# A change to a kernel

A Trainium2 kernel in Tile for eight cores. Each change is traced through the code before it is run; then its result is given, and at the end why.

## The inputs

From the reference program:

~~~python
kernel_name = 'mk_decoder_preln_d1_seqx_r4_0e44dd'
~~~

The reference program's inputs, by name, type and shape, before any split over the cores:

~~~text
x: bfloat16 [4, 512, 256]
ctx_768: bfloat16 [4, 512, 192]
L0_attn_Wq: bfloat16 [256, 256]
L0_attn_Wk: bfloat16 [256, 256]
L0_attn_Wv: bfloat16 [256, 256]
L0_attn_Wo: bfloat16 [256, 256]
L0_attn_bo: bfloat16 [256]
L0_xattn_Wq: bfloat16 [256, 256]
L0_xattn_bq: bfloat16 [256]
L0_xattn_Wkv: bfloat16 [192, 512]
L0_xattn_bkv: bfloat16 [512]
L0_xattn_Wo: bfloat16 [256, 256]
L0_xattn_bo: bfloat16 [256]
L0_ffn_gate_weight: bfloat16 [8, 256]
L0_ffn_ln_gamma: bfloat16 [256]
L0_ffn_ln_beta: bfloat16 [256]
L0_ffn_wi: bfloat16 [8, 256, 1024]
L0_ffn_wo: bfloat16 [8, 1024, 256]
L0_ffn_conf_w1: bfloat16 [128, 256]
L0_ffn_conf_b1: bfloat16 [128]
L0_ffn_conf_w2: bfloat16 [1, 128]
L0_ffn_conf_b2: bfloat16 [1]
L0_ffn_comp_w: bfloat16 [1, 256]
L0_ffn_comp_b: bfloat16 [1]
~~~

## The kernel

This version passes the check below. Parts that the changes do not touch are left out, as marked.

~~~python
import numpy as np
import ml_dtypes
import concourse.bass as bass
import concourse.tile as tile
from concourse import mybir
BF = mybir.dt.bfloat16
F32 = mybir.dt.float32
F16 = mybir.dt.float16
I32 = mybir.dt.int32
U32 = mybir.dt.uint32
ALU = mybir.AluOpType
ACTF = mybir.ActivationFunctionType
AX = mybir.AxisListType
NH = 16
EPS = 1e-5
NB = 11
ALLC = [list(range(8))]
def input_shard_spec():
    return {
        "x": (("core_a", "core_b"), None, None),
        "ctx_768": (("core_a", "core_b"), None, None),
    }
def host_tables():
# ... lines 24 to 54 left out
    e8 = np.tile(np.arange(8)[None, :], (128, 1))
    tc0 = np.concatenate(
        [np.eye(128), tri, np.ones((128, 128)), mh, 8.0 - e8, np.tile(np.arange(160)[None, :], (128, 1))], axis=1
# ... lines 58 to 65 left out
def kernel(tc, ins, outs):
# ... lines 67 to 78 left out
    ):
        cache = {}
        marks = {}
        def t(name, shape, dt=BF):
            if name not in cache:
                cache[name] = sb.tile(shape, dt, name=name)
            return cache[name]
        def psc(shape=(128, 1024), dt=F32):
            return ps.tile(list(shape), dt, name="sc", tag="sc")
        def pm(shape, dt=F32):
            return ps.tile(shape, dt, name="m", tag="m")
        def po(shape, dt=F32):
            return ps.tile(shape, dt, name="o", tag="o")
# ... lines 92 to 96 left out
        c0 = t("c0", [128, 560])
# ... lines 98 to 102 left out
        ident, tri, ones = c0[:, 0:128], c0[:, 128:256], c0[:, 256:384]
# ... lines 104 to 118 left out
        cx = t("cx", [128, 4, 256])
# ... lines 120 to 161 left out
        V = t("V", [128, 4, NH, 17])
# ... lines 163 to 167 left out
        mhf = t("mhf", [128, 8], F32)
        def swap_weights(i, cp_):
            s4 = wqkv[:, i].rearrange("p k (a two) -> p k a two", two=2)
            d4 = wsw[:, i].rearrange("p k (a two) -> p k a two", two=2)
            cp_(d4[:, :, :, 0], s4[:, :, :, 1])
            cp_(d4[:, :, :, 1], s4[:, :, :, 0])
        def mask8(eng, dst, src, hs=range(8)):
            h0, h1 = hs[0], hs[-1] + 1
            if eng == "v":
                n = h1 - h0
                nc.vector.tensor_tensor(
                    out=dst[:, h0:h1],
                    in0=src[:, None, :].to_broadcast([128, n, 128]),
                    in1=mh[:, h0:h1, None].to_broadcast([128, n, 128]),
                    op=ALU.mult,
                )
                return
            for h in hs:
                if eng == "s":
                    nc.scalar.activation(dst[:, h], src, ACTF.Copy, scale=mhf[:, h : h + 1])
                else:
                    nc.gpsimd.tensor_scalar(
                        out=dst[:, h], in0=src, scalar1=mhf[:, h : h + 1], scalar2=1.0, op0=ALU.mult, op1=ALU.mult
                    )
        xnT = t("xnT", [128, 2, 4, 2, 64])
        QTm = t("QTm", [128, 2, 2, 8, 128])
        Q2m = t("Q2m", [128, 2, 2, 8, 128])
        KT = t("KT", [128, 2, 512])
        K2T = t("K2T", [128, 2, 512])
        xq = t("xq", [128, 2, 2, 128])
        xn = t("xn", [128, 2, 2, 256])
        qr = t("qr", [128, 2, 2, 128])
        def rsqrt(o, v, eps=EPS):
            if eps:
                nc.gpsimd.tensor_scalar(out=o, in0=v, scalar1=eps, scalar2=1.0, op0=ALU.add, op1=ALU.mult)
                v = o
            marks["pow"] = nc.gpsimd.tensor_tensor(out=o, in0=v, in1=mhalf[:, 0 : o.shape[1]], op=ALU.pow)
        def s1_stats(u):
            st = t(f"st1{u}", [128, 2, 6], F32)
            mv = t(f"mv1{u}", [128, 2, 2], F32)
            for i in range(2):
                nc.vector.bn_stats(out=st[:, i], in_=xs[:, u, i])
            for i in range(2):
                nc.vector.bn_aggr(out=mv[:, i], in_=st[:, i])
            rs = t(f"rs1{u}", [128, 2], F32)
            nc.scalar.activation(rs[:], mv[:, :, 1], ACTF.Ln, bias=epsb[:, 0:1])
            nc.scalar.activation(rs[:], rs[:], ACTF.Exp, scale=-0.5)
            return mv, rs
        def s1_norm(u, mv, rs):
            for i in range(2):
                marks["xn"] = nc.vector.tensor_scalar(
                    out=xn[:, u, i], in0=xs[:, u, i], scalar1=mv[:, i, 0:1], scalar2=rs[:, i : i + 1], op0=ALU.subtract, op1=ALU.mult
                )
        def s1_transpose(u):
            sp = po([128, 2, 128])
            for k in range(2):
                for i in range(2):
                    nc.tensor.matmul(sp[:, k], lhsT=xn[:, u, i, k * 128 : (k + 1) * 128], rhs=sel[:, i], start=(i == 0), stop=(i == 1))
            nc.scalar.copy(xq[:, u], sp[:])
            for i in range(2):
                pt = pm([128, 2, 128], BF)
                for k in range(2):
                    nc.tensor.transpose(pt[:, k], xn[:, u, i, k * 128 : (k + 1) * 128], ident)
                nc.scalar.copy(xnT[:, :, 2 * u : 2 * u + 2, i, :], pt[:].rearrange("p k (a j) -> p k a j", a=2))
        def s1_qproj(u):
            qp = po([128, 2, 2, 128])
            for ct in range(2):
                for s in range(2):
                    w = wqkv[:, 0] if s == 0 else wsw[:, 0]
                    for k in range(2):
                        nc.tensor.matmul(
                            qp[:, ct, s], lhsT=w[:, k, ct * 128 : (ct + 1) * 128], rhs=xq[:, u, k], start=(k == 0), stop=(k == 1)
                        )
            return qp
        def s1_qrope(u, qp):
            tq = wk.tile([128, 2, 2, 128], BF, name="tq")
            nc.vector.tensor_tensor(
                out=tq[:], in0=qp[:], in1=tabq[:, u, None].to_broadcast([128, 2, 2, 128]), op=ALU.mult
            )
            nc.vector.tensor_tensor(out=qr[:, u], in0=tq[:, :, 0], in1=tq[:, :, 1], op=ALU.add)
        def s1_kproj(u, ct, kp):
            for s in range(2):
                w = wqkv[:, 1] if s == 0 else wsw[:, 1]
                for k in range(2):
                    nc.tensor.matmul(
                        kp[:, s],
                        lhsT=w[:, k, ct * 128 : (ct + 1) * 128],
                        rhs=xnT[:, k, 2 * u : 2 * u + 2],
                        start=(k == 0),
                        stop=(k == 1),
                    )
        def s1_krope(u, ct, kp, via_act=False):
            if via_act:
                kr = wk.tile([128, 2, 256], BF, name="kr", bufs=1)
                nc.scalar.copy(kr[:], kp)
                kp = kr[:]
            tk = wk.tile([128, 2, 256], BF, name="tk")
            nc.vector.tensor_tensor(out=tk[:], in0=kp, in1=tabk[:, u], op=ALU.mult)
            nc.vector.tensor_tensor(out=KT[:, ct, 256 * u : 256 * u + 256], in0=tk[:, 0], in1=tk[:, 1], op=ALU.add)
        def s1_v(u):
            vp = pm([128, 2, 256])
            for j in range(2):
                for k in range(2):
                    nc.tensor.matmul(vp[:, j], lhsT=xnT[:, k, 2 * u + j], rhs=wqkv[:, 2, k], start=(k == 0), stop=(k == 1))
            nc.scalar.copy(V[:, 2 * u : 2 * u + 2, :, 0:16], vp[:].rearrange("p j (h d) -> p j h d", d=16))
        def g_kv1():
            for ct in range(2):
                ks = pm([128, 2, 256])
                s1_kproj(1, ct, ks)
                s1_krope(1, ct, ks[:])
                yield
            s1_v(1)
# ... lines 280 to 283 left out
        def make_chunks(a, u):
            if a == 0:
                kts = [[0]] if u == 0 else [[0, 1], [2]]
                cs = [[(ct, kt, 0)] for g in kts for ct in range(2) for kt in g]
                cs.append([(0, 2 * u + 1, 64), (1, 2 * u + 1, 64)])
            else:
                cs = [[(ct, kt, 0)] for ct in range(2) for kt in range(4)]
            ph = {"a": a, "u": u, "total": sum(len(c) for c in cs) * 8, "n": 0, "O": None}
            return [(ph, c, i == len(cs) - 1) for i, c in enumerate(cs)]
        def scores(chunk):
            ph, c, _ = chunk
            a, u = ph["a"], ph["u"]
            sc = psc()
            n = 0
            for ct, kt, q0 in c:
                w = 128 - q0
                K, Q = (KT, QTm) if a == 0 else (K2T, Q2m)
                hw = 512 // w
                for h0 in range(0, 8, hw):
                    hn = min(8, hw)
                    nc.tensor.matmul(
                        sc[:, n : n + hn * w],
                        lhsT=K[:, ct, kt * 128 : (kt + 1) * 128],
                        rhs=Q[:, u, ct, h0 : h0 + hn, q0:128],
                        start=True,
                        stop=q0 == 0,
                    )
                    if q0:
                        nc.tensor.matmul(
                            sc[:, n : n + hn * w],
                            lhsT=ident,
                            rhs=mneg[:, None, :].to_broadcast([128, hn, w]),
                            start=False,
                            stop=True,
                        )
                    n += hn * w
            return sc
        def expo(chunk, sc):
            ph, c, _ = chunk
            u = ph["u"]
            if c[0][2] == 0:
                P = Pb[:, pcount[0] % 4]
                pcount[0] += 1
                last_exp[0] = nc.scalar.activation(P.rearrange("p h q -> p (h q)"), sc[:], ACTF.Exp, scale=0.25)
                return [P], (P[:, :, 0:64] if ph["a"] == 0 and c[0][1] == 2 * u else None)
            P = Ph[u]
            v = P[:].rearrange("p c h q -> p (c h) q")[:, :, 64:128]
            nc.scalar.activation(v, sc[:].rearrange("p (c q) -> p c q", q=64), ACTF.Exp, scale=0.25)
            return [P[:, 0], P[:, 1]], None
        def cut(v):
            if v is not None:
                n = v.shape[1]
                nc.vector.tensor_tensor(out=v, in0=v, in1=mdiag[:, None, :].to_broadcast([128, n, 64]), op=ALU.mult)
        def pv(chunk, Ps):
            ph, c, _ = chunk
            if ph["O"] is None:
                ph["O"] = po([128, NH, 17])
            Vt = V if ph["a"] == 0 else V2
            for (ct, kt, q0), P in zip(c, Ps):
                for h in range(8):
                    ph["n"] += 1
                    nc.tensor.matmul(
                        ph["O"][:, ct * 8 + h, :],
                        lhsT=P[:, h, :],
                        rhs=Vt[:, kt, ct * 8 + h, :],
                        start=ph["n"] == 1,
                        stop=ph["n"] == ph["total"],
                        skip_group_check=True,
                    )
        def attention(chunks, sides):
            active = []
            done = StopIteration
            scs = {0: scores(chunks[0])}
            s1_second_q()
            scs[1] = scores(chunks[1])
            held = []
            for i, c in enumerate(chunks):
                Ps, v = expo(c, scs[i])
                cut(v)
                if i == 9:
                    pv(c, Ps)
                    held += [10, 11]
                elif c[2] or i == 16:
                    pv(c, Ps)
                if i + 2 < len(chunks) and i not in (8, 9):
                    scs[i + 2] = scores(chunks[i + 2])
                active += [f() for f in sides.get(i, [])]
                active = [g for g in active if next(g, done) is not done]
                if i != 9 and not (c[2] or i == 16):
                    pv(c, Ps)
                for j in held:
                    scs[j] = scores(chunks[j])
                held = []
            for g in active:
                run(g)
        def run(g):
            for _ in g:
                pass
        def attn_slow(a, u, mbt):
            O = po([128, NH, 17])
            Vt = V if a == 0 else V2
            for hd in range(NH):
                ct, h = hd // 8, hd % 8
                sp = pm([128, 512])
                if a == 0:
                    nc.tensor.matmul(sp[:], lhsT=QTm[:, u, ct, h, :], rhs=KT[:, ct, :], start=True, stop=True)
                else:
                    nc.tensor.matmul(sp[:], lhsT=Q2m[:, u, ct, h, :], rhs=K2T[:, ct, :], start=True, stop=True)
                ss = wk.tile([128, 512], F32, name="ss", bufs=1)
                if a == 0:
                    nc.vector.tensor_tensor(out=ss[:], in0=sp[:], in1=mbt[:, u, :], op=ALU.add)
                else:
                    nc.vector.tensor_copy(ss[:], sp[:])
                mx = wk.tile([128, 1], F32, name="mx", bufs=1)
# ... lines 398 to 400 left out
                nc.scalar.activation(pp, ss[:], ACTF.Exp, scale=0.25, bias=mx[:])
                tp = pm([128, 4, 128], BF)
                for kt in range(4):
                    nc.tensor.transpose(tp[:, kt], pp[:, kt * 128 : (kt + 1) * 128], ident)
                pT = xnT[:, 1].rearrange("p a b j -> p a (b j)")
                nc.vector.tensor_copy(pT, tp[:])
                for kt in range(4):
                    nc.tensor.matmul(O[:, hd, :], lhsT=pT[:, kt], rhs=Vt[:, kt, hd, :], start=(kt == 0), stop=(kt == 3))
            return O
        def g_norm(a, u, getO, wo_i, res_in, res_out):
            if a == 1:
                nc.gpsimd.tensor_tensor(out=x2b[:, u], in0=x2[:, u], in1=bo2[:], op=ALU.add)
            O = getO()
            rc = rcs[:, a, u]
            nc.vector.reciprocal(rc, O[:, :, 16])
            cxh = wk.tile([128, NH, 16], BF, name="cxh")
            marks["cxh"] = nc.vector.tensor_tensor(
                out=cxh[:], in0=O[:, :, 0:16], in1=rc[:, :, None].to_broadcast([128, NH, 16]), op=ALU.mult
            )
            yield
            pt = pm([128, 2, 128], BF)
            cf2 = cxh[:].rearrange("p h d -> p (h d)")
            for k in range(2):
                nc.tensor.transpose(pt[:, k], cf2[:, k * 128 : (k + 1) * 128], ident)
            cT = wk.tile([128, 2, 128], BF, name="cT")
            nc.vector.tensor_copy(cT[:], pt[:])
            yield
            yp = pm([128, 256])
            for k in range(2):
                nc.tensor.matmul(yp[:], lhsT=cT[:, k], rhs=w3[:, wo_i, k], start=(k == 0), stop=(k == 1))
# ... lines 431 to 434 left out
        xb = t("xb", [128, 2, 256], F32)
        colT = t("colT", [128, 26], F32)
        bo2 = t("bo2", [128, 256], F32)
        bmh = t("bmh", [128, 2, 8], F32)
        def g_q2(u):
            st = t(f"st2{u}", [128, 6], F32)
            mv = t(f"mv2{u}", [128, 2], F32)
            nc.vector.bn_stats(out=st[:], in_=x2[:, u])
            nc.vector.bn_aggr(out=mv[:], in_=st[:])
            rs = t(f"rs2{u}", [128, 1], F32)
            rsqrt(rs[:], mv[:, 1:2])
            xc = wk.tile([128, 256], BF, name="xc", bufs=1)
            nc.vector.tensor_scalar(out=xc[:], in0=x2[:, u], scalar1=mv[:, 0:1], scalar2=None, op0=ALU.subtract)
            yield
            yield
            pt = pm([128, 2, 128], BF)
            for k in range(2):
                nc.tensor.transpose(pt[:, k], xc[:, k * 128 : (k + 1) * 128], ident)
            xT = wk.tile([128, 2, 128], BF, name="xT")
            nc.vector.tensor_copy(xT[:], pt[:])
            dr = wk.tile([128, 128], BF, name="dr", bufs=1)
            nc.vector.tensor_scalar(out=dr[:], in0=ident, scalar1=rs[:, 0:1], scalar2=None, op0=ALU.mult)
            yield
            qp = pm([128, 3, 128])
            for ct in range(2):
                for k in range(2):
                    nc.tensor.matmul(
                        qp[:, ct], lhsT=w3[:, 1, k, ct * 128 : (ct + 1) * 128], rhs=xT[:, k], start=(k == 0), stop=(k == 1)
                    )
            nc.tensor.matmul(qp[:, 2], lhsT=ones, rhs=dr[:], start=True, stop=True)
            R = wk.tile([128, 128], F32, name="R", bufs=1)
            nc.scalar.copy(R[:], qp[:, 2])
            q2 = wk.tile([128, 2, 128], BF, name="q2")
            def mask(eng, ct, h0, h1):
                bq, dst = colT[:, 4 + ct : 5 + ct], Q2m[:, u, ct]
                if eng == "v":
                    n = h1 - h0
                    nc.vector.scalar_tensor_tensor(
                        out=dst[:, h0:h1],
                        in0=q2[:, ct, None, :].to_broadcast([128, n, 128]),
                        scalar=bq,
                        in1=mh[:, h0:h1, None].to_broadcast([128, n, 128]),
                        op0=ALU.add,
                        op1=ALU.mult,
                    )
                    return
                for h in range(h0, h1):
                    if eng == "s":
                        nc.scalar.activation(
                            dst[:, h], q2[:, ct], ACTF.Identity, scale=mhf[:, h : h + 1], bias=bmh[:, ct, h : h + 1]
                        )
                    else:
                        nc.gpsimd.tensor_scalar(
                            out=dst[:, h], in0=q2[:, ct], scalar1=bq, scalar2=mhf[:, h : h + 1], op0=ALU.add, op1=ALU.mult
                        )
            nc.vector.tensor_tensor(out=q2[:, 0], in0=qp[:, 0], in1=R[:], op=ALU.mult)
            if u == 0:
                mask("v", 0, 0, 4)
                mask("g", 0, 4, 6)
                mask("s", 0, 6, 8)
            else:
                mask("v", 0, 0, 6)
                mask("g", 0, 6, 8)
            nc.vector.tensor_tensor(out=q2[:, 1], in0=qp[:, 1], in1=R[:], op=ALU.mult)
            mask("g", 1, 4, 8)
            mask("v", 1, 0, 4)
        z = t("z", [128, 2, 256])
        resid = t("resid", [128, 2, 256], F32)
        def g_norm34(u):
            st = t(f"st3{u}", [128, 6], F32)
            mv = t(f"mv3{u}", [128, 2], F32)
            nc.vector.bn_stats(out=st[:], in_=x3[:, u])
            nc.vector.bn_aggr(out=mv[:], in_=st[:])
            va = t(f"va{u}", [128, 2], F32)
            y = t(f"y{u}", [128, 2], F32)
            fr[u] = [mv, y[:, 1:2]]
            xc = wk.tile([128, 256], BF, name="xc", bufs=1)
            nc.vector.tensor_scalar(out=va[:, 0:1], in0=mv[:, 1:2], scalar1=1.0 + EPS, scalar2=EPS * EPS, op0=ALU.mult, op1=ALU.add)
            nc.vector.tensor_scalar(out=va[:, 1:2], in0=mv[:, 1:2], scalar1=EPS, scalar2=None, op0=ALU.add)
            nc.vector.tensor_scalar(out=xc[:], in0=x3[:, u], scalar1=mv[:, 0:1], scalar2=None, op0=ALU.subtract)
            rsqrt(y[:], va[:], 0.0)
            if u == 0:
                yield
            yield
            pt = pm([128, 2, 128], BF)
            for k in range(2):
                nc.tensor.transpose(pt[:, k], xc[:, k * 128 : (k + 1) * 128], ident)
            zT = wk.tile([128, 2, 128], BF, name="zT")
            nc.vector.tensor_copy(zT[:], pt[:])
            yield
            lp = pm([128, 8])
            for k in range(2):
                nc.tensor.matmul(lp[:], lhsT=zT[:, k], rhs=gwg[:, k], start=(k == 0), stop=(k == 1))
            l = t(f"l{u}", [128, 8], F32)
            nc.vector.scalar_tensor_tensor(out=l[:], in0=lp[:], scalar=y[:, 0:1], in1=gateb[:], op0=ALU.mult, op1=ALU.add)
            with tc.issue_after(gating(u, l).ins):
                nc.vector.tensor_scalar(
                    out=z[:, u], in0=x3[:, u], scalar1=mv[:, 0:1], scalar2=y[:, 0:1], op0=ALU.subtract, op1=ALU.mult
                )
        def residual(u):
            mv, r3 = fr[u][0:2]
            rc2 = t(f"rc2{u}", [128, 2], F32)
            nc.vector.tensor_scalar(out=rc2[:, 0:1], in0=r3, scalar1=1.0, scalar2=None, op0=ALU.add)
            nc.vector.tensor_tensor(out=rc2[:, 1:2], in0=mv[:, 0:1], in1=r3, op=ALU.mult)
            nc.vector.tensor_scalar(
                out=resid[:, u], in0=x3[:, u], scalar1=rc2[:, 0:1], scalar2=rc2[:, 1:2], op0=ALU.mult, op1=ALU.subtract
            )
# ... lines 542 to 548 left out
        def gating(u, lp):
            oh = ohc[:, 8 * u : 8 * u + 8]
            m = t(f"gm{u}", [128, 2], F32)
            nc.vector.tensor_reduce(out=m[:, 0:1], in_=lp[:], axis=AX.X, op=ALU.max)
            v = t(f"gv{u}", [128, 8], F32)
            nc.vector.scalar_tensor_tensor(out=v[:], in0=lp[:], scalar=m[:, 0:1], in1=w8, op0=ALU.is_equal, op1=ALU.mult)
            mv = t(f"gmv{u}", [128, 1], F32)
            nc.vector.tensor_reduce(out=mv[:], in_=v[:], axis=AX.X, op=ALU.max)
            lgs[u] = (lp, m)
            return nc.vector.tensor_scalar(out=oh, in0=v[:], scalar1=mv[:, 0:1], scalar2=None, op0=ALU.is_equal)
        lgs = {}
        def weight(u):
# ... lines 561 to 572 left out
        def route(u):
            oh = ohc[:, 8 * u : 8 * u + 8]
            rk = pm([128, 2, 8])
            nc.tensor.matmul(rk[:, 0], lhsT=tri, rhs=oh, start=True, stop=True)
            nc.tensor.matmul(rk[:, 1], lhsT=ones, rhs=oh, start=True, stop=True)
            P = t(f"Pm{u}", [128, 384])
            r = t(f"rt{u}", [128, 4], F32)
            sc8 = t(f"sc8{u}", [128, 8], F32)
            nc.vector.scalar_tensor_tensor(
                out=sc8[:], in0=rk[:, 0], scalar=1.0, in1=oh, op0=ALU.mult, op1=ALU.mult, accum_out=r[:, 0:1]
            )
            nc.vector.scalar_tensor_tensor(
                out=P[:, 0:256].rearrange("p (e j) -> p e j", e=8),
                in0=iota32[:, None, :].to_broadcast([128, 8, 32]),
                scalar=r[:, 0:1],
                in1=oh[:, :, None].to_broadcast([128, 8, 32]),
                op0=ALU.is_equal,
                op1=ALU.mult,
            )
            nc.vector.tensor_copy(t(f"xe{u}", [128, 4, 8], F32)[:, 3], rk[:, 1])
            return [rk, r, P]
        def gather(u, P, s0, s1, XT, on_act=(1,)):
            gp = [po([128, s1 - s0]), pm([128, s1 - s0])]
            for k in range(2):
                nc.tensor.matmul(gp[k][:], lhsT=z[:, u, k * 128 : (k + 1) * 128], rhs=P[:, s0:s1], start=True, stop=True)
            for k in range(2):
                sc_, bi = colT[:, k : k + 1], colT[:, 2 + k : 3 + k]
                if k in on_act:
                    nc.scalar.activation(XT[:, k, s0:s1], gp[k][:], ACTF.Identity, scale=sc_, bias=bi)
                else:
                    marks["XT", u] = nc.vector.tensor_scalar(
                        out=XT[:, k, s0:s1], in0=gp[k][:], scalar1=sc_, scalar2=bi, op0=ALU.mult, op1=ALU.add
                    )
# ... lines 606 to 636 left out
        def flat(ap, pat):
            return ap.rearrange(pat)
# ... lines 639 to 646 left out
        def spare(u, which, k):
            if u == 0:
                w = wix[:, k] if which == 0 else wox[:, k].rearrange("p (h i) d -> p h (i d)", h=2)
                return [w[:, 0], w[:, 1]]
            w = alias[(which, k)]
            return list(w) if isinstance(w, tuple) else [w[:, 0:1024], w[:, 1024:2048]]
        def spare_weights(u):
# ... lines 654 to 663 left out
            for k in range(3):
                s = spare(u, 1, k)
                ev = nc.values_load(xidi[0:1, k : k + 1], engines=(mybir.EngineType.Pool,), min_val=0, max_val=7)
                for h in range(2):
                    nc.gpsimd.tensor_copy(s[h], wo[:, bass.ds(ev, 1), 4 * h : 4 * h + 4].rearrange("p o i d -> p (o i d)"))
        def w_up(u, b, k, i):
            if b < 8:
                return wi[:, b, k, i * 128 : (i + 1) * 128]
            return spare(u, 0, b - 8)[k][:, i * 128 : (i + 1) * 128]
        def w_down(u, b, i):
            if b < 8:
                return wo[:, b, i]
            return spare(u, 1, b - 8)[i // 4][:, (i % 4) * 256 : (i % 4 + 1) * 256]
        def combine_matrix(u):
            P = fr[u][4]
            pt = pm([128, 3, 128], BF)
            for g in range(3):
                nc.tensor.transpose(pt[:, g], P[:, g * 128 : (g + 1) * 128], ident)
            PT = t(f"PT{u}", [128, 3, 128])
            nc.scalar.copy(PT[:], pt[:])
        hTs = [t(f"hT{u}", [128, NB, 8, 32]) for u in range(2)]
        XTs = [t(f"XT{u}", [128, 2, 352]) for u in range(2)]
        def blocks_of(g):
            return list(range(4 * g, min(NB, 4 * g + 4)))
        def g_up(u, g, hold):
            hp = psc([128, 4, 8, 32])
            hold[(u, g)] = hp
            for j, b in enumerate(blocks_of(g)):
# ... lines 692 to 701 left out
        def gelu(u, g, hold):
            nb = len(blocks_of(g))
            nc.scalar.activation(
                hTs[u][:, 4 * g : 4 * g + nb].rearrange("p b i s -> p (b i s)"),
                hold[(u, g)][:, 0:nb].rearrange("p b i s -> p (b i s)"),
                ACTF.Gelu,
            )
        def g_down(u, g):
# ... lines 710 to 722 left out
            if (u, g) == (1, 2):
                nc.vector.tensor_copy(Ys[u][0 : 32 * nb, g], yp[0 : 32 * nb])
            else:
                nc.scalar.copy(Ys[u][0 : 32 * nb, g], yp[0 : 32 * nb])
        Ys = [t(f"Y{u}", [128, 3, 256]) for u in range(2)]
        for u in range(2):
            nc.gpsimd.memset(Ys[u][96:128, 2], 0.0)
        def g_front(u):
            yield from g_norm34(u)
            if u == 0:
                yield
            yield
            fr[u] += route(u)
            yield
            gather(u, fr[u][4], 0, 256, XTs[u])
        def ohcount():
            rflat = rcs[:].rearrange("p a u h -> p (a u h)")
            lt = t("lt", [128, 64], F32)
            nc.vector.tensor_scalar(out=lt[:], in0=rflat, scalar1=1e25, scalar2=None, op0=ALU.is_lt)
            sf = t("sf", [128, 64], F32)
            cnt = t("cnt", [128, 1], F32)
            nc.vector.scalar_tensor_tensor(
                out=sf[:], in0=rflat, scalar=1e-30, in1=lt[:], op0=ALU.is_gt, op1=ALU.mult, accum_out=cnt[:]
            )
            nc.vector.tensor_copy(ohc[:, 16:17], cnt[:])
# ... lines 748 to 752 left out
        def exchange_onehots():
            with tc.collective(replica_groups=ALLC, shared_outs=[ohall[:]], sems=1) as cc:
                (recv,) = cc.sems
                cc.remote_dma_broadcast_einops(ohall[:], ohc[:], remote_sem=recv, repeat="R p f -> S p R f")
                cc.wait_inc(recv, 16, acquire=[ohall[:]])
        def capacity_sums():
            om = t("om", [128, 2, 8, 16])
            os_ = t("os", [128, 2, 16])
            for a in range(2):
                nc.vector.tensor_tensor(
                    out=om[:, a], in0=ohall[:, :, 0:16], in1=cf[:, 8 * a : 8 * a + 8, None].to_broadcast([128, 8, 16]), op=ALU.mult
                )
                with nc.allow_low_precision("sums of at most eight one-hots are exact"):
                    nc.vector.tensor_reduce(out=os_[:, a], in_=om[:, a].rearrange("p r f -> p f r"), axis=AX.X, op=ALU.add)
        def capacity():
            os_ = t("os", [128, 2, 16])
            rg = pm([128, 2, 8])
            for u in range(2):
                seq = [(tri, ohc[:, 8 * u : 8 * u + 8]), (trip, os_[:, 1, 8 * u : 8 * u + 8])]
# ... lines 772 to 776 left out
            for u in range(2):
                kk = wk.tile([128, 8], F32, name="kk")
# ... lines 779 to 783 left out
        def combine(u, gs):
            if gs[0] == 0:
                fr[u].append(pm([128, 256]))
            for g in gs:
                nc.tensor.matmul(fr[u][-1][:], lhsT=cache[f"PT{u}"][:, g], rhs=Ys[u][:, g], start=(g == 0), stop=(g == 2))
        def finish(u):
            nc.vector.scalar_tensor_tensor(
                out=fin[:, u], in0=fr[u][-1][:], scalar=keep[:, u : u + 1], in1=resid[:, u], op0=ALU.mult, op1=ALU.add
            )
        def output(u):
            with tc.collective(replica_groups=ALLC, shared_outs=[every[u]], sems=1) as cc:
                (recv,) = cc.sems
                cc.remote_dma_broadcast_einops(every[u], fin[:, u], remote_sem=recv, repeat="R p f -> S p R f")
                cc.wait_inc(recv, 16, acquire=[every[u]])
            ev_ = every[u].rearrange("p (b two) d -> p b two d", two=2)
            if u == 0:
                nc.sync.dma_start(out=ov[u], in_=ev_)
            else:
                nc.sync.dma_start(out=ov[u, :, 0:2], in_=ev_[:, 0:2])
                nc.scalar.dma_start(out=ov[u, :, 2:4], in_=ev_[:, 2:4])
        hold = {}
        def g_first():
            yield from g_up(0, 0, hold)
            gelu(0, 0, hold)
            yield from g_up(0, 1, hold)
            gelu(0, 1, hold)
            yield from g_down(0, 0)
            combine_matrix(0)
            yield 160
            gather(0, fr[0][4], 256, 352, XTs[0], (0, 1))
            yield 80
            yield from g_down(0, 1)
        def take(g, ns):
            while ns > 0:
                n = next(g, None)
                if n is None:
                    return
                ns -= n
        def moe_tail(chain, gaps, fill):
            for i, _ in enumerate(chain):
                take(fill, gaps[i])
            take(fill, 1e9)
            with tc.issue_after(marks["XT", 1].ins):
                run(g_extras(1, *fr[1][2:5]))
                spare_weights(1)
            with tc.issue_after(marks["wi"].ins):
                capacity_sums()
                for u in range(2):
# ... lines 832 to 849 left out
            run(g_down(1, 1))
            run(g_down(1, 2))
            combine(1, [0, 1, 2])
            finish(1)
            output(1)
        def g_ckv():
            ptc = pm([128, 26], BF)
            nc.tensor.transpose(ptc[:], rows[:], ident[0:26, 0:26])
            nc.vector.tensor_copy(colT[:], ptc[:])
            gate_setup()
            yield
            cxT = xs[:].rearrange("p a b (c d) -> p a (b c) d", d=128)
            for kt in range(4):
                if kt == 2:
                    yield
                pt = pm([128, 2, 128], BF)
                for k in range(2):
                    nc.tensor.transpose(pt[:, k], cx[:, kt, k * 128 : (k + 1) * 128], ident)
                nc.scalar.copy(cxT[:, :, kt], pt[:])
            def keys(ct, act):
                kp = pm([128, 512])
                for k in range(2):
                    nc.tensor.matmul(kp[:], lhsT=wkv[:, k, ct * 128 : (ct + 1) * 128], rhs=cxT[:, k], start=(k == 0), stop=(k == 1))
                b = colT[:, 6 + ct : 7 + ct]
                if act:
                    nc.scalar.activation(K2T[:, ct], kp[:], ACTF.Identity, bias=b)
                else:
                    nc.vector.tensor_scalar(out=K2T[:, ct], in0=kp[:], scalar1=b, scalar2=None, op0=ALU.add)
            def values(kt2):
                vp = pm([128, 2, 256])
                for j in range(2):
                    for k in range(2):
                        nc.tensor.matmul(vp[:, j], lhsT=cxT[:, k, 2 * kt2 + j], rhs=wkv[:, k, 256:512], start=(k == 0), stop=(k == 1))
                (nc.scalar.copy if kt2 == 0 else nc.vector.tensor_copy)(
                    V2[:, 2 * kt2 : 2 * kt2 + 2, :, 0:16], vp[:].rearrange("p j (h d) -> p j h d", d=16)
                )
            yield
            keys(0, True)
            nc.gpsimd.memset(V2[:, :, :, 16:17], 1.0)
            bvb = t("bvb", [128, 2, 128])
            for k in range(2):
                nc.gpsimd.tensor_copy(bvb[:, k], colT[:, 24 + k : 25 + k].to_broadcast([128, 128]))
            yield
            values(0)
            yield
            values(1)
            yield
            keys(1, False)
            bp = pm([128, 256])
            for k in range(2):
                nc.tensor.matmul(bp[:], lhsT=bvb[:, k], rhs=w3[:, 2, k], start=(k == 0), stop=(k == 1))
            nc.vector.tensor_tensor(out=bo2[:], in0=bp[:], in1=bob[:, 1], op=ALU.add)
            gate_bias()
        def gate_setup():
            for k in range(2):
                nc.gpsimd.tensor_scalar(
                    out=gwg[:, k], in0=colT[:, 8 + 8 * k : 16 + 8 * k], scalar1=colT[:, k : k + 1], scalar2=1.0, op0=ALU.mult, op1=ALU.mult
                )
                nc.gpsimd.tensor_copy(gwb[:, k], colT[:, 8 + 8 * k : 16 + 8 * k])
                nc.gpsimd.tensor_copy(bbc[:, k], colT[:, 2 + k : 3 + k].to_broadcast([128, 128]))
                nc.gpsimd.tensor_scalar(
                    out=bmh[:, k], in0=mhf[:], scalar1=colT[:, 4 + k : 5 + k], scalar2=1.0, op0=ALU.mult, op1=ALU.mult
                )
        def gate_bias():
            gp = pm([128, 8])
            for k in range(2):
                nc.tensor.matmul(gp[:], lhsT=bbc[:, k], rhs=gwb[:, k], start=(k == 0), stop=(k == 1))
            nc.vector.tensor_copy(gateb[:], gp[:])
        E = mybir.EngineType
        with tc.manual_schedule(engines={E.PE}):
            nc.gpsimd.tensor_copy(mhf[:], mh)
            mneg = t("mneg", [128, 64])
            nc.gpsimd.tensor_scalar(out=mneg[:], in0=mdiag, scalar1=-1.0, scalar2=30000.0, op0=ALU.add, op1=ALU.mult)
            swap_weights(0, nc.gpsimd.tensor_copy)
            swap_weights(1, nc.gpsimd.tensor_copy)
            st = s1_stats(0)
            s1_norm(0, *st)
            s1_transpose(0)
            with tc.issue_after(marks["xn"].ins):
                st = s1_stats(1)
            qp = s1_qproj(0)
            s1_qrope(0, qp)
            kp = psc([128, 2, 2, 256])
            s1_kproj(0, 0, kp[:, 0])
            s1_kproj(0, 1, kp[:, 1])
            s1_norm(1, *st)
            mask8("g", QTm[:, 0, 1], qr[:, 0, 1])
            mask8("v", QTm[:, 0, 0], qr[:, 0, 0], range(0, 5))
            s1_krope(0, 0, kp[:, 0], True)
            mask8("s", QTm[:, 0, 0], qr[:, 0, 0], range(5, 8))
            s1_krope(0, 1, kp[:, 1], True)
            s1_transpose(1)
            s1_v(0)
            def s1_second_q():
                qp = s1_qproj(1)
                s1_qrope(1, qp)
                mask8("g", QTm[:, 1, 1], qr[:, 1, 1])
                mask8("v", QTm[:, 1, 0], qr[:, 1, 0])
            for u in range(2):
                nc.gpsimd.tensor_tensor(out=xb[:, u], in0=xo[:, u], in1=bob[:, 0], op=ALU.add)
            phases = [make_chunks(a, u) for a in range(2) for u in range(2)]
            OP = [p[0][0] for p in phases]
            def g_chain(u):
                yield from g_norm(0, u, lambda: OP[u]["O"], 0, xb[:, u], x2[:, u])
                yield from g_q2(u)
            def g_chain3(u):
                yield from g_norm(1, u, lambda: OP[2 + u]["O"], 2, x2b[:, u], x3[:, u])
                yield from g_front(u)
            fill = g_first()
            attention(
                sum(phases, []),
                {
                    1: [g_kv1],
                    2: [lambda: g_chain(0)],
                    4: [g_ckv],
                    9: [lambda: g_chain(1)],
                    17: [lambda: g_chain3(0)],
                },
            )
            with tc.issue_after(last_exp[0].ins):
                nc.scalar.preload_act_table_set("gelu_and_others")
            def second():
                for n, _ in enumerate(g_chain3(1)):
                    if n == 0:
                        with tc.issue_after(marks["cxh"].ins):
                            run(g_extras(0, *fr[0][2:5]))
                    if n == 2:
                        with tc.issue_after(marks["pow"].ins):
                            spare_weights(0)
                        ohcount()
                    if n == 4:
                        exchange_onehots()
                    yield
            moe_tail(second(), [450, 400, 1850, 450, 1150, 750, 0], fill)
        tc.no_sync_barrier()
        pc = pm([128, 8])
        nc.tensor.matmul(pc[:], lhsT=ones, rhs=ohall[:, :, 16], start=True, stop=True)
        tot = t("tot", [1, 1], F32)
        nc.vector.tensor_reduce(out=tot[:], in_=pc[0:1, :], axis=AX.X, op=ALU.add)
        flag = t("flag", [1, 1], I32)
        nc.vector.tensor_copy(flag[:], tot[:])
        rv = nc.values_load(flag[0:1, 0:1], min_val=0, max_val=65536)
        with tc.If(rv < 65536):
            mbt = cx[:].rearrange("p a b -> p (a b)").rearrange("p (a b) -> p a b", a=2)
            nc.sync.dma_start(out=mbt, in_=mb_d[bass.ds(hh, 1)].rearrange("o p u w -> (o p) u w"))
            for u in range(2):
                run(g_norm(0, u, lambda: attn_slow(0, u, mbt), 0, xb[:, u], x2[:, u]))
                run(g_q2(u))
            for u in range(2):
                run(g_norm(1, u, lambda: attn_slow(1, u, None), 2, x2b[:, u], x3[:, u]))
                run(g_front(u))
            run(g_extras(0, *fr[0][2:5]))
# ... lines 1002 to 1006 left out
~~~

## The check

Each version is built for the chip and then run in the instruction-level simulator with its race detector on. The run must end, and the outputs must be finite and agree with the reference within bounds. A version can fail by a data race, a semaphore race, a deadlock, NaN or inf, wrong values, a read of memory that it has not written, or a refusal by the build. The simulator fills memory that was never written with NaN and refuses most reads of bytes that still belong to an earlier tile. Tile gives a tile its slot at its first write; tiles of one tag take their slots in the order in which the code first writes them, while other ready work may be reordered; a deadlock over slots is found when the kernel is built.

## Change 1, to the kernel above

~~~diff
--- before.py
+++ after.py
@@ -258,9 +258,9 @@
                     )
         def s1_krope(u, ct, kp, via_act=False):
             if via_act:
-                kr = wk.tile([128, 2, 256], BF, name="kr", bufs=1)
-                nc.scalar.copy(kr[:], kp)
-                kp = kr[:]
+                kr = t(f"Y{ct}", [128, 3, 256])[:, 0:2]
+                marks["kr"] = nc.scalar.copy(kr, kp)
+                kp = kr
             tk = wk.tile([128, 2, 256], BF, name="tk")
             nc.vector.tensor_tensor(out=tk[:], in0=kp, in1=tabk[:, u], op=ALU.mult)
             nc.vector.tensor_tensor(out=KT[:, ct, 256 * u : 256 * u + 256], in0=tk[:, 0], in1=tk[:, 1], op=ALU.add)
@@ -306,9 +306,9 @@
                         lhsT=K[:, ct, kt * 128 : (kt + 1) * 128],
                         rhs=Q[:, u, ct, h0 : h0 + hn, q0:128],
                         start=True,
-                        stop=q0 == 0,
+                        stop=q0 == 0 or u == 1,
                     )
-                    if q0:
+                    if q0 and u == 0:
                         nc.tensor.matmul(
                             sc[:, n : n + hn * w],
                             lhsT=ident,
@@ -329,7 +329,7 @@
             P = Ph[u]
             v = P[:].rearrange("p c h q -> p (c h) q")[:, :, 64:128]
             nc.scalar.activation(v, sc[:].rearrange("p (c q) -> p c q", q=64), ACTF.Exp, scale=0.25)
-            return [P[:, 0], P[:, 1]], None
+            return [P[:, 0], P[:, 1]], (v if u == 1 else None)
         def cut(v):
             if v is not None:
                 n = v.shape[1]
@@ -350,31 +350,30 @@
                         stop=ph["n"] == ph["total"],
                         skip_group_check=True,
                     )
-        def attention(chunks, sides):
-            active = []
-            done = StopIteration
+        def attention(chunks, gens, plan):
+            def step(i, where):
+                for g in plan.get((i, where), "").split():
+                    next(gens[g], None)
             scs = {0: scores(chunks[0])}
-            s1_second_q()
+            step(0, "Q")
             scs[1] = scores(chunks[1])
-            held = []
             for i, c in enumerate(chunks):
                 Ps, v = expo(c, scs[i])
                 cut(v)
-                if i == 9:
+                early = c[2] or i == 16
+                if early:
                     pv(c, Ps)
-                    held += [10, 11]
-                elif c[2] or i == 16:
-                    pv(c, Ps)
+                step(i, "A")
                 if i + 2 < len(chunks) and i not in (8, 9):
                     scs[i + 2] = scores(chunks[i + 2])
-                active += [f() for f in sides.get(i, [])]
-                active = [g for g in active if next(g, done) is not done]
-                if i != 9 and not (c[2] or i == 16):
+                step(i, "B")
+                if i == 9:
+                    for j in (10, 11):
+                        scs[j] = scores(chunks[j])
+                    step(i, "H")
+                if not early:
                     pv(c, Ps)
-                for j in held:
-                    scs[j] = scores(chunks[j])
-                held = []
-            for g in active:
+            for g in gens.values():
                 run(g)
         def run(g):
             for _ in g:
@@ -446,14 +445,13 @@
             xc = wk.tile([128, 256], BF, name="xc", bufs=1)
             nc.vector.tensor_scalar(out=xc[:], in0=x2[:, u], scalar1=mv[:, 0:1], scalar2=None, op0=ALU.subtract)
             yield
-            yield
             pt = pm([128, 2, 128], BF)
             for k in range(2):
                 nc.tensor.transpose(pt[:, k], xc[:, k * 128 : (k + 1) * 128], ident)
             xT = wk.tile([128, 2, 128], BF, name="xT")
-            nc.vector.tensor_copy(xT[:], pt[:])
             dr = wk.tile([128, 128], BF, name="dr", bufs=1)
-            nc.vector.tensor_scalar(out=dr[:], in0=ident, scalar1=rs[:, 0:1], scalar2=None, op0=ALU.mult)
+            with tc.issue_after(nc.vector.tensor_copy(xT[:], pt[:]).ins):
+                nc.vector.tensor_scalar(out=dr[:], in0=ident, scalar1=rs[:, 0:1], scalar2=None, op0=ALU.mult)
             yield
             qp = pm([128, 3, 128])
             for ct in range(2):
@@ -462,14 +460,12 @@
                         qp[:, ct], lhsT=w3[:, 1, k, ct * 128 : (ct + 1) * 128], rhs=xT[:, k], start=(k == 0), stop=(k == 1)
                     )
             nc.tensor.matmul(qp[:, 2], lhsT=ones, rhs=dr[:], start=True, stop=True)
-            R = wk.tile([128, 128], F32, name="R", bufs=1)
-            nc.scalar.copy(R[:], qp[:, 2])
             q2 = wk.tile([128, 2, 128], BF, name="q2")
             def mask(eng, ct, h0, h1):
                 bq, dst = colT[:, 4 + ct : 5 + ct], Q2m[:, u, ct]
                 if eng == "v":
                     n = h1 - h0
-                    nc.vector.scalar_tensor_tensor(
+                    marks["mask"] = nc.vector.scalar_tensor_tensor(
                         out=dst[:, h0:h1],
                         in0=q2[:, ct, None, :].to_broadcast([128, n, 128]),
                         scalar=bq,
@@ -487,7 +483,9 @@
                         nc.gpsimd.tensor_scalar(
                             out=dst[:, h], in0=q2[:, ct], scalar1=bq, scalar2=mhf[:, h : h + 1], op0=ALU.add, op1=ALU.mult
                         )
-            nc.vector.tensor_tensor(out=q2[:, 0], in0=qp[:, 0], in1=R[:], op=ALU.mult)
+            Rs = wk.tile([128, 128], F32, name="R", bufs=1)
+            nc.vector.tensor_copy(Rs[:], qp[:, 2])
+            nc.vector.tensor_tensor(out=q2[:, 0], in0=qp[:, 0], in1=Rs[:], op=ALU.mult)
             if u == 0:
                 mask("v", 0, 0, 4)
                 mask("g", 0, 4, 6)
@@ -495,7 +493,8 @@
             else:
                 mask("v", 0, 0, 6)
                 mask("g", 0, 6, 8)
-            nc.vector.tensor_tensor(out=q2[:, 1], in0=qp[:, 1], in1=R[:], op=ALU.mult)
+            with tc.issue_after(marks["mask"].ins):
+                nc.vector.tensor_tensor(out=q2[:, 1], in0=qp[:, 1], in1=Rs[:], op=ALU.mult)
             mask("g", 1, 4, 8)
             mask("v", 1, 0, 4)
         z = t("z", [128, 2, 256])
@@ -513,8 +512,6 @@
             nc.vector.tensor_scalar(out=va[:, 1:2], in0=mv[:, 1:2], scalar1=EPS, scalar2=None, op0=ALU.add)
             nc.vector.tensor_scalar(out=xc[:], in0=x3[:, u], scalar1=mv[:, 0:1], scalar2=None, op0=ALU.subtract)
             rsqrt(y[:], va[:], 0.0)
-            if u == 0:
-                yield
             yield
             pt = pm([128, 2, 128], BF)
             for k in range(2):
@@ -729,8 +726,6 @@
             nc.gpsimd.memset(Ys[u][96:128, 2], 0.0)
         def g_front(u):
             yield from g_norm34(u)
-            if u == 0:
-                yield
             yield
             fr[u] += route(u)
             yield
@@ -856,16 +851,15 @@
             ptc = pm([128, 26], BF)
             nc.tensor.transpose(ptc[:], rows[:], ident[0:26, 0:26])
             nc.vector.tensor_copy(colT[:], ptc[:])
-            gate_setup()
             yield
             cxT = xs[:].rearrange("p a b (c d) -> p a (b c) d", d=128)
-            for kt in range(4):
-                if kt == 2:
-                    yield
-                pt = pm([128, 2, 128], BF)
-                for k in range(2):
-                    nc.tensor.transpose(pt[:, k], cx[:, kt, k * 128 : (k + 1) * 128], ident)
-                nc.scalar.copy(cxT[:, :, kt], pt[:])
+            for h in range(2):
+                pt = pm([128, 2, 2, 128], BF)
+                for j in range(2):
+                    for k in range(2):
+                        nc.tensor.transpose(pt[:, k, j], cx[:, 2 * h + j, k * 128 : (k + 1) * 128], ident)
+                nc.scalar.copy(cxT[:, :, 2 * h : 2 * h + 2], pt[:])
+            yield
             def keys(ct, act):
                 kp = pm([128, 512])
                 for k in range(2):
@@ -883,8 +877,9 @@
                 (nc.scalar.copy if kt2 == 0 else nc.vector.tensor_copy)(
                     V2[:, 2 * kt2 : 2 * kt2 + 2, :, 0:16], vp[:].rearrange("p j (h d) -> p j h d", d=16)
                 )
-            yield
             keys(0, True)
+            with tc.issue_after(marks["pow"].ins):
+                gate_setup()
             nc.gpsimd.memset(V2[:, :, :, 16:17], 1.0)
             bvb = t("bvb", [128, 2, 128])
             for k in range(2):
@@ -892,13 +887,15 @@
             yield
             values(0)
             yield
+            keys(1, False)
+            yield
             values(1)
             yield
-            keys(1, False)
             bp = pm([128, 256])
             for k in range(2):
                 nc.tensor.matmul(bp[:], lhsT=bvb[:, k], rhs=w3[:, 2, k], start=(k == 0), stop=(k == 1))
             nc.vector.tensor_tensor(out=bo2[:], in0=bp[:], in1=bob[:, 1], op=ALU.add)
+            yield
             gate_bias()
         def gate_setup():
             for k in range(2):
@@ -929,22 +926,24 @@
                 st = s1_stats(1)
             qp = s1_qproj(0)
             s1_qrope(0, qp)
-            kp = psc([128, 2, 2, 256])
-            s1_kproj(0, 0, kp[:, 0])
-            s1_kproj(0, 1, kp[:, 1])
+            kps = [psc([128, 2, 256]), psc([128, 2, 256])]
+            s1_kproj(0, 0, kps[0])
+            s1_kproj(0, 1, kps[1])
             s1_norm(1, *st)
+            s1_krope(0, 0, kps[0][:], True)
             mask8("g", QTm[:, 0, 1], qr[:, 0, 1])
             mask8("v", QTm[:, 0, 0], qr[:, 0, 0], range(0, 5))
-            s1_krope(0, 0, kp[:, 0], True)
-            mask8("s", QTm[:, 0, 0], qr[:, 0, 0], range(5, 8))
-            s1_krope(0, 1, kp[:, 1], True)
+            s1_krope(0, 1, kps[1][:], True)
+            with tc.issue_after(marks["kr"].ins):
+                mask8("s", QTm[:, 0, 0], qr[:, 0, 0], range(5, 8))
             s1_transpose(1)
             s1_v(0)
-            def s1_second_q():
+            def g_second_q():
                 qp = s1_qproj(1)
                 s1_qrope(1, qp)
                 mask8("g", QTm[:, 1, 1], qr[:, 1, 1])
                 mask8("v", QTm[:, 1, 0], qr[:, 1, 0])
+                yield
             for u in range(2):
                 nc.gpsimd.tensor_tensor(out=xb[:, u], in0=xo[:, u], in1=bob[:, 0], op=ALU.add)
             phases = [make_chunks(a, u) for a in range(2) for u in range(2)]
@@ -958,12 +957,31 @@
             fill = g_first()
             attention(
                 sum(phases, []),
+                {"q": g_second_q(), "kv": g_kv1(), "ck": g_ckv(), "c0": g_chain(0), "c1": g_chain(1), "c3": g_chain3(0)},
                 {
-                    1: [g_kv1],
-                    2: [lambda: g_chain(0)],
-                    4: [g_ckv],
-                    9: [lambda: g_chain(1)],
-                    17: [lambda: g_chain3(0)],
+                    (0, "Q"): "q",
+                    (2, "B"): "c0",
+                    (3, "B"): "c0 kv",
+                    (4, "B"): "c0 kv",
+                    (5, "B"): "kv c0 ck",
+                    (6, "B"): "c0",
+                    (7, "B"): "ck",
+                    (8, "B"): "ck",
+                    (9, "B"): "c1 ck",
+                    (9, "H"): "c1",
+                    (10, "B"): "c1 ck",
+                    (11, "B"): "ck",
+                    (12, "B"): "c1",
+                    (13, "B"): "c1",
+                    (14, "B"): "ck",
+                    (15, "B"): "ck",
+                    (17, "B"): "c3",
+                    (18, "A"): "c3",
+                    (19, "A"): "c3",
+                    (21, "A"): "c3",
+                    (22, "A"): "c3",
+                    (23, "B"): "c3",
+                    (25, "A"): "c3",
                 },
             )
             with tc.issue_after(last_exp[0].ins):
~~~

### Trace

1. Hunks in order.
 - `s1_krope`: the `kr` scratch becomes columns 0:2 of tile `Y{ct}`; `marks["kr"]` is added.
 - `scores`: for `u == 1` the half chunk loses its `mneg` matmul and stops at once.
 - `expo`: for `u == 1` the half chunk hands `v` to `cut`.
 - `attention`: side generators follow a `plan`, with resume points Q, A, B, H.
 - `g_q2`: one yield removed; `dr` queued behind the `xT` copy; `R` now copied on the Vector engine; the second `q2` multiply queued behind `marks["mask"]`.
 - `g_norm34`, `g_front`: the extra yields for `u == 0` go.
 - `g_ckv`: `gate_setup()` moves from the first segment to after `keys(0, True)`; transposes go in pairs; `keys(1)` precedes `values(1)`; a yield is added before `gate_bias`.
 - Prologue: two `sc` tiles `kps` instead of one; the order of `mask8` and `s1_krope` changes; `s1_second_q` becomes a generator.

2. Is the `Y` scratch legal? `Ys = [t(f"Y{u}", [128, 3, 256]) ...]` and the memset of `[96:128, 2]` are executed above the manual schedule, so `t` returns the cached tile. `[:, 0:2]` is [128, 2, 256] BF, the shape that `tk` needs. It does not touch index 2. The scratch copy writes all of 0:2 before the multiply reads it, and the later `g_down` writes to the same tile get Tile's tracked ordering. Closed.

3. Do two `psc` tiles before `scores(chunks[0])` stall? The number of `sc` buffers is in omitted lines. Each `kps` tile is read once, by `nc.scalar.copy(kr, kp)`, and both copies are written before the first `scores`. They depend on key projections already issued on PE, so release of either tile waits on no later PE work. [128, 2, 256] F32 is 2 KiB, one bank. The two accumulation groups in it run one after the other, each finishing before the next start. No cycle in this spot.

4. Half chunk for `u == 1`: `w = 64`, `hw = 8`, `hn = 8`, so each matmul writes 512 fp32, one bank, with start and stop both true. `v` is [128, 16, 64], and `cut` multiplies by `mdiag[:, None, :]`, whose width is 64 since `mneg` [128, 64] is made from it. Zero or one times exp equals what the additive -30000 gave. `cut(v)` comes before `pv`, and for `c[2]` the `pv` follows. Values agree.

5. Chunk numbers: phase (0,0) has 3 chunks, 0–2; (0,1) has 4 + 2 + 1 = 7, 3–9; (1,0) has 8, 10–17; (1,1) has 18–25. Scores of 10 and 11 are skipped at i = 8 and 9 and issued at i = 9 after B. Scores of 12 come at i = 10. Each `scs` entry exists before its use. First trip: `scores(0)`, then "q", `scores(1)`. Last trip: i = 25 is early, then A finishes c3. Fine.

6. `kv` runs at 3, 4, 5: ct 0, ct 1, then `s1_v(1)`. Chunk 7 (ct 0, kt 2) is scored at i = 5 before B and chunk 8 at i = 6; the `KT` columns were traced at (3,B) and (4,B). `pv(7)` follows `s1_v` at (5,B). That ordering holds.

7. `c0` resumes at (2,B), (3,B), (4,B), (5,B), (6,B). Segment 1: `reciprocal` and `cxh`. Segment 2: `cT`. Segment 3: `yp`, the residual (lines 431 to 434 left out), then statistics of `g_q2`, `rsqrt` and `xc` up to its first yield. Segment 4: `xT` and `dr`. Segment 5: `qp`, `Rs`, both `q2` halves and all masks. Could the omitted lines hide a yield? `second()` places `marks["pow"]` use at `n == 2` and the exchange at `n == 4`; with no hidden yield, `n == 2` is the end of the segment holding `rsqrt` and `n == 4` the one holding `gating`. A hidden yield would put the exchange before the `u = 1` one-hots. So segment 5 falls at (6,B).

8. `ck` resumes at 5, 7, 8, 9, 10, 11, 14, 15, eight in all. Segment 1 (5,B): transposes `rows` into `colT`. Segment 2 (7,B): `cxT`. Segment 3 (8,B): `keys(0, True)`, then `gate_setup()`, `V2` ones, `bvb`. Then `values(0)`, `keys(1)`, `values(1)`, `bo2`, `gate_bias`. For attention this suffices: `scores(10)` at i = 9 follows `keys(0)`; chunk 14 is scored at i = 12 after `keys(1)` at (10,B); `pv(12)` follows `values(1)` at (11,B).

9. What does moving `gate_setup` do to its products? It writes `gwg`, `gwb`, `bbc` and `bmh`. `gwg` is read in `g_norm34` at (22,A), and `bbc` and `gwb` at (15,B): both late enough. Who reads `bmh`? In `g_q2`, for `u == 0`, `mask("s", 0, 6, 8)` executes `nc.scalar.activation(dst[:, h], q2[:, ct], ACTF.Identity, scale=mhf[:, h : h + 1], bias=bmh[:, ct, h : h + 1])` for h = 6 and 7. That is segment 5 of `c0`, at (6,B). The write `out=bmh[:, k]` is traced at (8,B). The read comes first.

10. Is there an earlier writer? `bmh = t("bmh", [128, 2, 8], F32)` only allocates; the printed code writes it nowhere but in `gate_setup`, which has one printed call. Before the change that call was in `g_ckv`'s first segment, started at i = 4, ahead of `c0`'s masks at i = 7. Now Tile sees a read with no prior writer: no read-after-write edge can exist, and the later write is only ordered after the read. Scheduling cannot rescue it, because that later write is ordered after the read; the `issue_after(marks["pow"].ins)` edge only constrains the writer and does not lead to this activation.
 `bq`, by contrast, comes from `colT`, traced at (5,B), so the Vector and GpSimd masks have their operand.

11. Remaining places. `marks["pow"]` exists at (8,B), set at (4,B). `marks["mask"]` is set by `mask("v", 0, ...)` just before its use. `Rs` on the Vector engine reads PSUM once and writes SBUF, and each `q2` multiply has one PSUM input, which respects the Trainium skill's PSUM page: a VectorE instruction may take at most one tensor input from PSUM. `c1` at (9,B), (9,H), (10,B), (12,B), (13,B) finishes before `scores(18)` at i = 16. `c3` has seven segments and seven resumes, so `fr[0]` is complete for `g_extras`.
 The paired transpose tile [128, 2, 2, 128] BF is 1 KiB, inside one bank.

12. Weighing: one fault, certain on every schedule: the ScalarE masks of heads 6 and 7 take as bias two columns of `bmh` that nothing has written. Had a hidden yield delayed segment 5, `scores(10)` would instead read `Q2m` for `u = 0` before its writing, the same class. NaN in the query columns would be a consequence, but the unwritten read is met first. The forecast is a read of never-written memory.

Verdict before the run: it reads memory that it has not written, or goes out of bounds (chance of passing: 3 in 100).

### Result

The version read memory that it had not written, or went out of bounds.

~~~text
concourse.bass_interp.WorkerFailure: Worker process crashed during simulation: 1 (exit code 1), 2 (exit code 1), 3 (exit code 1), 4 (exit code 1), 5 (exit code 1), 6 (exit code 1), 7 (exit code 1), 8 (exit code 1)
Worker 1 raised RuntimeError: Attempt to read data for sbuf tensor bmh_215 (id: 47) accessed memory that's uninitialized
(The other workers' errors are in this exception's `raised`, and on stderr.)
~~~

## Trying a fix

Steps 9 and 10 found this fault: the message names `bmh_215`, the tile that the ScalarE mask reads before `gate_setup` writes it. A repair can write `bmh` after `colT` and before `c0`'s fifth segment; `g_ckv`'s first segment, at (5,B), does both.

~~~diff
--- before.py
+++ after.py
@@ -852,4 +852,8 @@
             nc.tensor.transpose(ptc[:], rows[:], ident[0:26, 0:26])
             nc.vector.tensor_copy(colT[:], ptc[:])
+            for k in range(2):
+                nc.gpsimd.tensor_scalar(
+                    out=bmh[:, k], in0=mhf[:], scalar1=colT[:, 4 + k : 5 + k], scalar2=1.0, op0=ALU.mult, op1=ALU.mult
+                )
             yield
             cxT = xs[:].rearrange("p a b (c d) -> p a (b c) d", d=128)
@@ -905,7 +909,4 @@
                 nc.gpsimd.tensor_copy(gwb[:, k], colT[:, 8 + 8 * k : 16 + 8 * k])
                 nc.gpsimd.tensor_copy(bbc[:, k], colT[:, 2 + k : 3 + k].to_broadcast([128, 128]))
-                nc.gpsimd.tensor_scalar(
-                    out=bmh[:, k], in0=mhf[:], scalar1=colT[:, 4 + k : 5 + k], scalar2=1.0, op0=ALU.mult, op1=ALU.mult
-                )
         def gate_bias():
             gp = pm([128, 8])
~~~

Both halves of `bmh` are now traced at (5,B), after `colT` and before the masks at (6,B), so Tile orders the reads behind the writes. No tile or byte is added. The gate products stay behind `marks["pow"]`, and their readers come at (15,B) and (22,A). What remains is a second fault hidden by the early stop, such as one in a left-out line; the printed order of reads and writes shows none. Chance of passing: 88 in 100.

The patched version passed the check.

The pass confirms that the bias tile now has a real producer ahead of its reader, and the check met no second fault behind the first; the patched version was not run on a chip. The patch cures the fault and adds no order beyond the true dependency. It gives up one part of the move: the `bmh` products no longer wait behind `marks["pow"]`, while the other gate products still do. Hunks not tested alone are not proven by the pass.

## Why change 1 failed

The deciding rule is that Tile derives dependencies from the order in which the code issues accesses: a read traced before its writer has no producer to wait for, and the later write is ordered behind it. The printed order and the message agree with it. Before the change, `gate_setup()` stood in the first segment of `g_ckv`, started ahead of the masks.

The fault is real on a chip as well: ScalarE would add whatever SBUF bytes lay there to the masked queries of two heads.

The trace in hindsight. The forecast was right, by the true cause, in steps 9 and 10; the message confirms the tensor. Recounted: 26 chunks, five `c0` resumes, eight `ck` resumes, seven `c3` resumes; all agree. Step 7 rested on left-out lines after `yp`, using the marks in `second()` to infer that no yield hides there; the results fit that inference. Step 3 left the number of `sc` buffers open; the failing version got as far as simulation and the patched version passed, so no slot deadlock was found. No second fault was named, and none showed.

To carry over. When a change moves a setup call to a later segment of an interleaved generator, list every tile the call writes and place each one's first reader, in the other generators too, on the new plan.
